# A change to a kernel

A Trainium2 kernel in raw Bass. Each change is traced through the code before it is run; then its result is given, and at the end why.

## The inputs

The reference program's inputs, by name, type and shape:

~~~text
x: float32 [64, 64, 1024]
itok_B_78_3631: int32 [64]
L0_cond_log_dt: float32 [64]
L0_cond_C: float32 [64, 64, 2]
L0_cond_log_A_real: float32 [64, 64]
L0_cond_A_imag: float32 [64, 64]
L0_cond_D: float32 [64]
L0_ffn_w_gate: float32 [2752, 1024]
L0_ffn_w_up: float32 [2752, 1024]
L0_ffn_w_down: float32 [1024, 2752]
~~~

## The kernel

This version passes the check below. Parts that the changes do not touch are left out, as marked.

~~~python
import math
from contextlib import ExitStack
import concourse.bass as bass
from concourse import mybir
ALU = mybir.AluOpType
ACT = mybir.ActivationFunctionType
F32 = mybir.dt.float32
F32R = mybir.dt.float32r
BF16 = mybir.dt.bfloat16
I32 = mybir.dt.int32
X = mybir.AxisListType.X
P = 128
QMAX = 127.0
S_MIN = 1e-8
ROUND = 1.5 * 2.0**23
def split_dims(x_shape, gate_shape):
    B, H, L = x_shape
    F = gate_shape[0]
    return dict(
        B=B, H=H, L=L, F=F,
        C=L // P,
        TILES=B * H // P,
        FC=-(-F // P),
        KROW=L + P,
    )
# ... lines 26 to 35 left out
def long_filters(nc, d, log_dt, C, log_A_real, A_imag, D, lengths, k_rev, ident, ones, identb, rounder, mask):
    H, B, L, NC = d["H"], d["B"], d["L"], d["C"]
    N = log_A_real.shape[1]
    H2 = H // 2
    R = 32
    Q = L // R
    assert N == 64 and 2 * N == P and Q == R
    with ExitStack() as ctx:
        def sb(name, shape, dt=F32):
            return ctx.enter_context(nc.sbuf_tensor(name, shape, dt))
        def sem(name):
            return ctx.enter_context(nc.semaphore(name))
# ... lines 48 to 55 left out
        cols = sb("cols", [P, 4, H2])
# ... lines 57 to 74 left out
        ps_cols = ctx.enter_context(nc.psum_tensor("ps_cols", [P, 4, H2], F32))
        HB = 512 // R
        ps_k = [ctx.enter_context(nc.psum_tensor(f"ps_k{b}", [R, HB, R], F32)) for b in range(H // HB)]
# ... lines 78 to 94 left out
        def _(sp):
            sp.dma_start(logs[:, 0:P], log_A_real.rearrange("(a b) n -> a (b n)", b=2)).then_inc(loaded, 16)
            sp.dma_start(logs[:, P:P + 2], log_dt.rearrange("(a b) -> a b", b=2)).then_inc(loaded, 16)
            sp.dma_start(a_im[:], A_imag.rearrange("(a b) n -> a (b n)", b=2)).then_inc(loaded, 16)
            sp.dma_start(c_in[:], C.rearrange("(a b) n two -> a (b n) two", b=2)).then_inc(loaded, 16)
            sp.dma_start(d_row[:], D.rearrange("(a h) -> a h", a=1)).then_inc(d_loaded, 16)
            sp.dma_start(len_i[:], lengths.rearrange("(a b) -> a b", a=1).to_broadcast([P, B])).then_inc(len_loaded, 16)
            sp.wait_ge(consts_ready, 1)
            sp.dma_start(k_rev[:, L:L + P], zeros[:]).then_inc(k_stored, 16)
            sp.wait_ge(k_copied, len(ps_k))
            for hp in range(2):
                sp.dma_start(k_rev[hp:H:2, 0:L].rearrange("a (q r) -> q a r", r=R), k_sb[:, hp]).then_inc(k_stored, 16)
            sp.wait_ge(k_stored, 48)
        @block.gpsimd
        def _(pool):
            pool.memset(ident[:], 0.0).then_inc(const_step, 1)
            pool.memset(last_one[:], 0.0).then_inc(const_step, 1)
            pool.memset(d_rows[:], 0.0)
            pool.memset(zeros[:], 0.0)
            pool.memset(ones[:], 1.0)
            pool.memset(rounder[:], ROUND)
            pool.iota(power_i[:, 0, :], [[-R, R]], base=R * (Q - 1), channel_multiplier=0)
            pool.iota(power_i[:, 1, :], [[-1, R]], base=R - 1, channel_multiplier=0)
            pool.iota(place_i[:], [[P, NC]], base=P - 1, channel_multiplier=-1)
            pool.wait_ge(const_step, 2)
            pool.affine_select(out=ident[:], in_=ident[:], compare_op=ALU.not_equal, fill=1.0, base=0,
                               pattern=[[-1, P]], channel_multiplier=1).then_inc(const_step, 1)
            pool.affine_select(out=last_one[:], in_=last_one[:], compare_op=ALU.not_equal, fill=1.0,
                               base=-(R - 1), pattern=[[1, R]], channel_multiplier=0).then_inc(const_step, 1)
            pool.wait_ge(const_step, 3)
            pool.tensor_copy(identb[:], ident[:]).then_inc(consts_ready, 1)
        @block.vector
        def _(dve):
            def tick(ins):
                count[0] += 1
                ins.then_inc(dve_step, 1)
                dve.wait_ge(dve_step, count[0])
            dve.wait_ge(loaded, 64)
# ... lines 133 to 228 left out
            for b in range(len(ps_k)):
                dve.wait_ge(k_done, b + 1)
                first = b // 2 * HB
                dve.tensor_copy(k_sb[:, b % 2, first:first + HB, :], ps_k[b][:]).then_inc(k_copied, 1)
        @block.scalar
        def _(act):
            act.wait_ge(dve_step, reached["half"])
            act.activation(small[:, 10, :], small[:, 3, :], ACT.Sin).then_inc(act_small, 1)
            act.activation(small[:, 11, :], small[:, 3, :], ACT.Sin, scale=0.5).then_inc(act_small, 1)
            act.activation(small[:, 5, :], small[:, 1, :], ACT.Tanh, scale=0.5).then_inc(act_small, 1)
            flat = "p k h r -> p (k h r)"
            act.wait_ge(dve_step, reached["decay"])
            act.activation(decay[:].rearrange(flat), decay[:].rearrange(flat), ACT.Exp).then_inc(act_big, 1)
            act.wait_ge(dve_step, reached["phase"])
            act.activation(sine[:].rearrange(flat), phase[:].rearrange(flat), ACT.Sin).then_inc(act_big, 1)
            act.activation(cosine[:].rearrange(flat), phase[:].rearrange(flat), ACT.Sin, scale=0.5).then_inc(act_big, 1)
        @block.tensor
        def _(pe):
            pe.wait_ge(consts_ready, 1)
            pe.wait_ge(dve_step, reached["small"])
            for k, src in enumerate((1, 2, 14, 15)):
                last = pe.transpose(ps_cols[:, k, :], small[:, src, :], ident[0:H2, 0:H2])
            last.then_inc(cols_done, 1)
            pe.wait_ge(dve_step, reached["tables"])
            for b in range(len(ps_k)):
                hp, first = b % 2, b // 2 * HB
                rows = slice(N * hp, N * hp + N)
                pe.matmul(ps_k[b][:], last_one[:], d_rows[0:1, hp, first:first + HB, :], start=True, stop=False,
                          skip_group_check=True).then_inc(d_added, 1)
                pe.wait_ge(d_added, b + 1)
                for j in range(HB):
                    pe.matmul(ps_k[b][:, j, :], high_re[rows, first + j, :], cosine[rows, 1, first + j, :],
                              start=False, stop=False, skip_group_check=True)
                    last = pe.matmul(ps_k[b][:, j, :], high_im[rows, first + j, :], sine[rows, 1, first + j, :],
                                     start=False, stop=True, skip_group_check=True)
                last.then_inc(k_done, 1)
def convolve_and_pack(nc, d, x, w_gate, w_up, w_down, k_rev, xq_dram, s_dram, ident, ones, identb, rounder, mask,
                      wgu, wd, sx_all):
    B, H, L, F, NC, TILES, FC, KROW = (d[k] for k in ("B", "H", "L", "F", "C", "TILES", "FC", "KROW"))
    GU_ITERS = FC
    DOWN_TILES = L // P
    DOWN_FIRST = GU_ITERS
    WEIGHT_ITERS = GU_ITERS + DOWN_TILES
    GU_UNITS = 2 * GU_ITERS
    BATCHES = -(-FC // NC)
    assert WEIGHT_ITERS <= TILES and BATCHES == 3 and F % 64 == 0 and FC % 2 == 0
    with ExitStack() as ctx:
        def sb(name, shape, dt=F32):
            return ctx.enter_context(nc.sbuf_tensor(name, shape, dt))
        def psum(name, shape, dt=F32):
            return ctx.enter_context(nc.psum_tensor(name, shape, dt))
        def sem(name):
            return ctx.enter_context(nc.semaphore(name))
        w_f32 = sb("w_f32", [P, 2 * F])
        w_int = sb("w_int", [P, F], BF16)
        w_inv = sb("w_inv", [P, 2, 2])
        w_max = sb("w_max", [P, 2])
        w_s = sb("w_s", [P, 2])
        s_cols = sb("s_cols", [P, GU_UNITS + DOWN_TILES])
        s_rows = sb("s_rows", [GU_UNITS + DOWN_TILES, P])
# ... lines 289 to 303 left out
        ps_w = [psum(f"ps_w{j}", [P, NC, P], BF16) for j in range(2)]
        ps_m = psum("ps_m", [P, P])
# ... lines 306 to 308 left out
        w_loaded = [sem(f"w_loaded{j}") for j in range(4)]
        down_loaded = [sem(f"down_loaded{j}") for j in range(2)]
# ... lines 311 to 325 left out
        w_step = sem("w_step")
        w_inv_ready = sem("w_inv_ready")
        w_rounded = sem("w_rounded")
        w_int_ready = sem("w_int_ready")
        w_turned = sem("w_turned")
        w_placed = sem("w_placed")
        s_turned = sem("s_turned")
        s_copied = sem("s_copied")
        s_stored = sem("s_stored")
        def row_of(i):
            return min(P * i, F - P) if isinstance(i, int) else P * i
        stage = ["gu"]
        def gate_stage(i):
            return i < GU_ITERS if isinstance(i, int) else stage[0] == "gu"
        def has(i, end):
            return not isinstance(i, int) or i < end
        def slot(par, u):
            return slice((2 * par + u) * L, (2 * par + u + 1) * L)
        def down_cols(k):
            return slice(k * L, min(F, (k + 1) * L))
        def pieces(i, k):
            return 2 * i + k if gate_stage(i) else BATCHES * i + (GU_UNITS - BATCHES * DOWN_FIRST) + k
        def run(eng, body, between=lambda: None):
            body(0, 0)
            body(1, 1)
            stage[0] = "gu"
            with eng.Fori(2, GU_ITERS - 5, 2) as i:
                body(i, 0)
                body(i + 1, 1)
            for i in range(GU_ITERS - 4, GU_ITERS):
                body(i, i % 2)
            between()
            stage[0] = "down"
            with eng.Fori(DOWN_FIRST, WEIGHT_ITERS - 3, 2) as i:
                body(i, 0)
                body(i + 1, 1)
            for i in range(WEIGHT_ITERS - 2, TILES):
                body(i, i % 2)
        block = ctx.enter_context(nc.Block())
        @block.sync
        def _(sp):
            def load_t(i, hh):
                src = bass.AP(tensor=k_rev.tensor, offset=(2 * i + hh) * KROW, ap=[[1, P], [1, L]])
                sp.dma_start(t_raw[:, hh, :], src).then_inc(t_loaded[hh], 16)
            def load_x(i):
                for hh in range(2):
                    sp.dma_start(x_rows[hh * B:(hh + 1) * B, :],
                                 x[:, bass.ds(2 * i + hh, 1), :].squeeze(1)).then_inc(x_loaded, 16)
            def load_gu(i, par, u):
                sp.dma_start(w_f32[:, slot(par, u)], (w_gate, w_up)[u][bass.ds(row_of(i), P), :]).then_inc(
                    w_loaded[2 * par + u], 16)
            def load_down(i, par):
                sp.dma_start(w_f32[:, par * F:(par + 1) * F],
                             w_down[bass.ds((i - DOWN_FIRST) * P, P), :]).then_inc(down_loaded[par], 16)
            load_t(0, 0)
            load_x(0)
            load_t(0, 1)
            for i in range(2):
                for u in range(2):
                    load_gu(i, i, u)
# ... lines 386 to 389 left out
                load_t(1, hh)
            def body(i, par):
                if gate_stage(i):
                    if has(i, GU_ITERS - 2):
                        sp.wait_ge(w_int_ready, pieces(i, 0) + 1)
                        load_gu(i + 2, par, 0)
                elif has(i, WEIGHT_ITERS - 2):
                    sp.wait_ge(w_int_ready, pieces(i, BATCHES))
                    load_down(i + 2, par)
                if has(i, TILES - 2):
                    sp.wait_ge(x_turned, 2 * i + 4)
                    load_x(i + 2)
                    sp.wait_ge(t_lo_done, 2 * i + 3)
                    load_t(i + 2, 0)
                if gate_stage(i) and has(i, GU_ITERS - 2):
                    sp.wait_ge(w_int_ready, pieces(i, 1) + 1)
                    load_gu(i + 2, par, 1)
                if isinstance(i, int) and i == GU_ITERS - 1:
                    sp.wait_ge(w_int_ready, GU_UNITS - 1)
                    load_down(DOWN_FIRST, 0)
                    sp.wait_ge(w_int_ready, GU_UNITS)
                    load_down(DOWN_FIRST + 1, 1)
                if not isinstance(i, int) or i >= 1:
                    store_xq(i - 1)
                if has(i, TILES - 2):
                    sp.wait_ge(t_lo_done, 2 * i + 4)
                    load_t(i + 2, 1)
                if isinstance(i, int) and i == TILES - 1:
                    store_scales(1)
                    store_xq(i)
            def store_xq(i):
                sp.wait_ge(xq_ready, i + 1)
                sp.dma_start(xq_dram[bass.ds(i, 1), :, :].squeeze(0), xq[:].rearrange("p c t -> p (c t)")).then_inc(xq_stored, 16)
            def store_scales(part):
                sp.wait_ge(s_copied, part + 1)
                full = FC - 1
                if part == 0:
                    for g in range(2):
                        sp.dma_start(s_dram[g, 0:full * P].rearrange("(t p) -> t p", p=P),
                                     s_rows[g * FC:g * FC + full, :]).then_inc(s_stored, 16)
                        sp.dma_start(s_dram[g, full * P:F].rearrange("(a p) -> a p", a=1),
                                     s_rows[g * FC + full:(g + 1) * FC, P - (F - full * P):P]).then_inc(s_stored, 16)
                    sp.wait_ge(s_stored, 64)
                else:
                    sp.dma_start(s_dram[2, 0:L].rearrange("(t p) -> t p", p=P),
                                 s_rows[0:DOWN_TILES, :]).then_inc(s_stored, 16)
                    sp.wait_ge(s_stored, 80)
            run(sp, body, lambda: store_scales(0))
            sp.wait_ge(xq_stored, 16 * TILES)
        @block.gpsimd
        def _(pool):
            def split_t(i, hh):
                pool.wait_ge(t_hi_done, 2 * i + hh + 1)
                pool.tensor_tensor(t_lo[:, hh, :], t_raw[:, hh, :], t_hi[:, hh, :].bitcast(F32),
                                   ALU.subtract).then_inc(t_lo_done, 1)
            def unround(i, par, k, turned):
                if gate_stage(i):
                    pool.wait_ge(w_rounded, 2 * i + k + 1)
                    src, out = w_f32[:, slot(par, k)][:, ::-1], w_int[:, k * L:(k + 1) * L]
                else:
                    pool.wait_ge(w_rounded, i + GU_UNITS - DOWN_FIRST + 1)
                    cols = down_cols(k)
                    src, out = w_f32[:, par * F + cols.start:par * F + cols.stop], w_int[:, cols]
                if turned is not None:
                    pool.wait_ge(w_turned, turned)
                pool.tensor_tensor(out, src, rounder[:].to_broadcast([P, out.shape[1]]),
                                   ALU.subtract).then_inc(w_int_ready, 1)
            unround(0, 0, 0, None)
            split_t(0, 0)
            split_t(0, 1)
            def body(i, par):
                if has(i, TILES - 1):
                    split_t(i + 1, 0)
                if gate_stage(i):
                    unround(i, par, 1, pieces(i, 1) - 1 if not isinstance(i, int) or i >= 1 else None)
                elif has(i, WEIGHT_ITERS - 1):
                    unround(i + 1, 1 - par, 0, pieces(i, 0) + 1)
                if has(i, TILES - 1):
                    split_t(i + 1, 1)
                if gate_stage(i):
                    if has(i, GU_ITERS - 1):
                        unround(i + 1, 1 - par, 0, pieces(i, 0) + 1)
                elif has(i, WEIGHT_ITERS - 1):
                    unround(i + 1, 1 - par, 1, pieces(i, 1) + 1)
                    unround(i + 1, 1 - par, 2, pieces(i, 2) + 1)
            def first_down():
                for k in range(BATCHES):
                    unround(DOWN_FIRST, 0, k, GU_UNITS)
            run(pool, body, first_down)
        @block.scalar
        def _(act):
            def t_high(i, hh):
                act.wait_ge(t_loaded[hh], 16 * i + 16)
                if not isinstance(i, int) or i >= 1:
                    act.wait_ge(conv_done, 2 * i + hh - 1)
                act.activation(t_hi[:, hh, :], t_raw[:, hh, :], ACT.Copy).then_inc(t_hi_done, 1)
            def u_high(i, hh):
                act.wait_ge(x_turned, 2 * i + hh + 1)
                if not isinstance(i, int) or i >= 1:
                    act.wait_ge(conv_done, 2 * i + hh - 1)
                act.activation(u_hi[:, hh, :], ps_x[hh][:], ACT.Copy).then_inc(u_hi_done, 1)
            def round_gu(i, par, u):
                act.wait_ge(w_inv_ready, i + 1)
                cols = slot(par, u)
                act.activation(w_f32[:, cols], w_f32[:, cols], ACT.Copy, scale=w_inv[:, par, u:u + 1],
                               bias=ROUND).then_inc(w_rounded, 1)
            def round_down(i, par):
                act.wait_ge(w_inv_ready, i + 1)
                cols = slice(par * F, (par + 1) * F)
                act.activation(w_f32[:, cols], w_f32[:, cols], ACT.Copy, scale=w_inv[:, par, 0:1],
                               bias=ROUND).then_inc(w_rounded, 1)
            def place_w(i, par, k):
                act.wait_ge(w_turned, pieces(i, k) + 1)
                if gate_stage(i):
                    dst = wgu[:, :, bass.ds(row_of(i) + k * F, P)]
                    act.activation(dst, ps_w[k][:], ACT.Copy).then_inc(w_placed, 1)
                    return
                bank = ps_w[(BATCHES * par + k) % 2]
                cols = bass.ds((i - DOWN_FIRST) * P, P)
                whole = min(NC, F // P - NC * k)
                last = act.activation(wd[:, NC * k:NC * k + whole, cols], bank[:, 0:whole, :], ACT.Copy)
                if k == BATCHES - 1:
                    half = F % P
                    last = act.activation(wd[0:half, FC - 1, cols], bank[0:half, whole, :], ACT.Copy)
                last.then_inc(w_placed, 1)
            round_gu(0, 0, 0)
# ... lines 516 to 519 left out
            round_gu(0, 0, 1)
            def body(i, par):
                if gate_stage(i):
                    if not isinstance(i, int) or i >= 1:
                        place_w(i - 1, 1 - par, 1)
                elif has(i, WEIGHT_ITERS - 1):
                    round_down(i + 1, 1 - par)
                if has(i, TILES - 1):
                    u_high(i + 1, 0)
                    t_high(i + 1, 0)
                if gate_stage(i):
                    if has(i, GU_ITERS - 1):
                        round_gu(i + 1, 1 - par, 0)
                elif has(i, WEIGHT_ITERS):
                    place_w(i, par, 0)
                    place_w(i, par, 1)
                if gate_stage(i):
                    place_w(i, par, 0)
                if has(i, TILES - 1):
                    u_high(i + 1, 1)
                    t_high(i + 1, 1)
                if gate_stage(i):
                    if has(i, GU_ITERS - 1):
                        round_gu(i + 1, 1 - par, 1)
                elif has(i, WEIGHT_ITERS):
                    place_w(i, par, 2)
                if isinstance(i, int) and i == WEIGHT_ITERS - 1:
                    act.wait_ge(s_stored, 64)
                    act.wait_ge(s_turned, 2)
                    act.activation(s_rows[0:DOWN_TILES, :], ps_m[0:DOWN_TILES, :], ACT.Copy).then_inc(s_copied, 1)
            def first_down():
                place_w(GU_ITERS - 1, (GU_ITERS - 1) % 2, 1)
                act.wait_ge(s_turned, 1)
                act.activation(s_rows[0:GU_UNITS, :], ps_m[0:GU_UNITS, :], ACT.Copy).then_inc(s_copied, 1)
                round_down(DOWN_FIRST, 0)
            run(act, body, first_down)
        @block.vector
        def _(dve):
            def scale_w(i, par):
                n = 2 if gate_stage(i) else 1
                if gate_stage(i):
                    for u in range(2):
                        dve.wait_ge(w_loaded[2 * par + u], 8 * i - 8 * par + 16)
                        ins = dve.tensor_reduce(w_max[:, u:u + 1], w_f32[:, slot(par, u)], X, ALU.max,
                                                apply_absolute_value=True)
                else:
                    dve.wait_ge(down_loaded[par], 8 * (i - DOWN_FIRST) - 8 * par + 16)
                    ins = dve.tensor_reduce(w_max[:, 0:1], w_f32[:, par * F:(par + 1) * F], X, ALU.max,
                                            apply_absolute_value=True)
                ins.then_inc(w_step, 1)
                dve.wait_ge(w_step, 3 * i + 1)
                dve.tensor_scalar(w_s[:, 0:n], w_max[:, 0:n], 1.0 / QMAX, S_MIN, ALU.mult, ALU.max).then_inc(w_step, 1)
                dve.wait_ge(w_step, 3 * i + 2)
                if not isinstance(i, int) or i >= 2:
                    rounded = 2 * i - 2 if gate_stage(i) or (isinstance(i, int) and i < DOWN_FIRST + 2) else i + GU_UNITS - DOWN_FIRST - 1
                    if isinstance(i, int) and i >= DOWN_FIRST:
                        rounded = GU_UNITS if i < DOWN_FIRST + 2 else rounded
                    dve.wait_ge(w_rounded, rounded)
                dve.reciprocal(w_inv[:, par, 0:n], w_s[:, 0:n]).then_inc(w_inv_ready, 1)
                if gate_stage(i):
                    kept = s_cols[:, 0:GU_UNITS].rearrange("p (u t) -> p t u", u=2)[:, bass.ds(i, 1), :].squeeze(1)
                else:
                    kept = s_cols[:, bass.ds(i + GU_UNITS - DOWN_FIRST, 1)]
                dve.tensor_copy(kept, w_s[:, 0:n]).then_inc(w_step, 1)
                dve.wait_ge(w_step, 3 * i + 3)
            def u_low(i, hh):
                dve.wait_ge(u_hi_done, 2 * i + hh + 1)
                dve.tensor_tensor(u_lo[:, hh, :], ps_x[hh][:], u_hi[:, hh, :].bitcast(F32),
                                  ALU.subtract).then_inc(u_lo_done, 1)
            def mask_y(i, par, hh):
                if hh == 0 and (not isinstance(i, int) or i >= 2):
                    dve.wait_ge(xq_ready, i - 1)
                dve.wait_ge(conv_done, 2 * i + hh + 1)
                dve.tensor_tensor(y[:, par, :, hh, :], ps_y[hh][:], mask[:], ALU.mult).then_inc(y_masked, 1)
            def scale_y(i):
                dve.wait_ge(max_turned, i + 1)
                dve.tensor_reduce(t_max[:], ps_m[:], X, ALU.max).then_inc(scale_step, 1)
                dve.wait_ge(scale_step, 4 * i + 1)
                dve.tensor_scalar(t_s[:], t_max[:], 1.0 / QMAX, S_MIN, ALU.mult, ALU.max).then_inc(scale_step, 1)
                dve.wait_ge(scale_step, 4 * i + 2)
                dve.reciprocal(t_inv[:], t_s[:]).then_inc(scale_step, 1)
                dve.tensor_copy(sx_all[:, bass.ds(i, 1)], t_s[:]).then_inc(scale_step, 1)
                dve.wait_ge(scale_step, 4 * i + 4)
                dve.tensor_scalar(diag[:], ident[:], t_inv[:], None, ALU.mult).then_inc(diag_ready, 1)
            def max_y(i, par):
                dve.wait_ge(y_masked, 2 * i + 2)
                dve.tensor_reduce(y_max[:], y[:, par].rearrange("p c h b -> p (h b) c"), X, ALU.max,
                                  apply_absolute_value=True).then_inc(y_max_done, 1)
            def quantise_y(i, par):
                dve.wait_ge(inv_spread, i + 1)
                v = y[:, par].rearrange("p c h b -> p c (h b)")
                dve.tensor_tensor(v, v, ps_i[:].unsqueeze(1).to_broadcast([P, NC, P]), ALU.mult).then_inc(y_scaled, 1)
                dve.wait_ge(y_scaled, i + 1)
                if not isinstance(i, int) or i >= 1:
                    dve.wait_ge(xq_stored, 16 * i)
                dve.tensor_scalar(xq[:], v, ROUND, ROUND, ALU.add, ALU.subtract).then_inc(xq_ready, 1)
            scale_w(0, 0)
            for hh in range(2):
                u_low(0, hh)
            scale_w(1, 1)
            def body(i, par):
                mask_y(i, par, 0)
                if not isinstance(i, int) or i >= 1:
                    scale_y(i - 1)
                if has(i, TILES - 1):
                    u_low(i + 1, 0)
                if has(i, TILES) and (not isinstance(i, int) or i >= 1):
                    quantise_y(i - 1, 1 - par)
                mask_y(i, par, 1)
                max_y(i, par)
                if has(i, TILES - 1):
                    u_low(i + 1, 1)
                if has(i, WEIGHT_ITERS - 2) and not (isinstance(i, int) and GU_ITERS - 2 <= i < GU_ITERS):
                    scale_w(i + 2, par)
            def first_down():
                for i in range(DOWN_FIRST, DOWN_FIRST + 2):
                    scale_w(i, i % 2)
            run(dve, body, first_down)
            scale_y(TILES - 1)
            quantise_y(TILES - 1, (TILES - 1) % 2)
        @block.tensor
        def _(pe):
            def await_x(i, hh):
                pe.wait_ge(x_loaded, 32 * i + 32)
# ... lines 644 to 664 left out
            def turn_w(i, par, k):
                m = pieces(i, k)
                pe.wait_ge(w_int_ready, m + 1)
                if not isinstance(i, int) or m >= 2:
                    pe.wait_ge(w_placed, m - 1)
                if gate_stage(i):
                    bank, start, stop = ps_w[k], k * L, (k + 1) * L
                else:
                    cols = down_cols(k)
                    bank, start, stop = ps_w[(BATCHES * par + k) % 2], cols.start, cols.stop
                for c, f in enumerate(range(start, stop, P)):
                    width = min(P, stop - f)
                    last = pe.transpose(bank[0:width, c, :], w_int[:, f:f + width], identb[:])
                last.then_inc(w_turned, 1)
            def turn_max(i):
                pe.wait_ge(y_max_done, i + 1)
                pe.transpose(ps_m[:], y_max[:], ident[:]).then_inc(max_turned, 1)
            def spread_inv(i):
                pe.wait_ge(diag_ready, i + 1)
                pe.matmul(ps_i[:], ones[:], diag[:], start=True, stop=True).then_inc(inv_spread, 1)
            def turn_scales(first, n, at, steps):
                pe.wait_ge(diag_ready, at)
                pe.wait_ge(w_step, steps)
                pe.transpose(ps_m[0:n, :], s_cols[:, first:first + n], ident[:]).then_inc(s_turned, 1)
            pe.wait_ge(x_loaded, 32)
            for hh in range(2):
                turn_x(0, hh)
            def body(i, par):
                last_one = isinstance(i, int) and i == TILES - 1
                for hh in range(2):
                    convolve(i, hh)
                    if not last_one:
                        await_x(i + 1, hh)
                    if not isinstance(i, int) or i >= 1:
                        if hh == 0:
                            turn_max(i - 1)
                        else:
                            spread_inv(i - 1)
                    if not last_one:
                        turn_x(i + 1, hh)
                    if has(i, WEIGHT_ITERS):
                        turn_w(i, par, hh if gate_stage(i) else 2 * hh)
                        if hh == 0 and not gate_stage(i):
                            turn_w(i, par, 1)
                if isinstance(i, int) and i == GU_ITERS - 1:
                    turn_scales(0, GU_UNITS, i, 3 * GU_ITERS)
                if isinstance(i, int) and i == WEIGHT_ITERS - 1:
                    turn_scales(GU_UNITS, DOWN_TILES, i, 3 * WEIGHT_ITERS)
                    pe.wait_ge(s_copied, 2)
            run(pe, body, lambda: pe.wait_ge(s_copied, 1))
            turn_max(TILES - 1)
            spread_inv(TILES - 1)
def feed_forward(nc, d, x, out, xq_dram, s_dram, identb, rounder, wgu, wd, sx_all):
    B, H, L, F, NC, TILES, FC = (d[k] for k in ("B", "H", "L", "F", "C", "TILES", "FC"))
    W = 512
    PAIRS = -(-F // W)
    HALVES = L // W
    assert PAIRS == 6 and HALVES == 2 and TILES % 2 == 0
    def piece(j):
        return slice(j * W, min(F, (j + 1) * W))
# ... lines 725 to 727 left out
    with ExitStack() as ctx:
        def sb(name, shape, dt=F32):
            return ctx.enter_context(nc.sbuf_tensor(name, shape, dt))
        def psum(name, shape, dt=F32):
            return ctx.enter_context(nc.psum_tensor(name, shape, dt))
        def sem(name):
            return ctx.enter_context(nc.semaphore(name))
# ... lines 735 to 769 left out
        out_ready = sem("out_ready")
        def run(eng, body):
            body(0, 0)
            body(1, 1)
            with eng.Fori(2, TILES - 3, 2) as t:
                body(t, 0)
                body(t + 1, 1)
            for t in range(TILES - 2, TILES):
                body(t, t % 2)
# ... lines 779 to 782 left out
        def _(sp):
            def load_xq(t, par):
                sp.dma_start(xq[:, par].rearrange("p c t -> p (c t)"), xq_dram[bass.ds(t, 1), :, :].squeeze(0)).then_inc(xq_loaded[par], 16)
            def load_res(t):
                for hh in range(2):
                    sp.dma_start(res[hh * B:(hh + 1) * B, :], x[:, bass.ds(2 * t + hh, 1), :].squeeze(1)).then_inc(res_loaded, 16)
            def store(t):
                sp.wait_ge(out_ready, HALVES * t + HALVES)
                for hh in range(2):
                    sp.dma_start(out[:, bass.ds(2 * t + hh, 1), :].squeeze(1), res[hh * B:(hh + 1) * B, :]).then_inc(out_stored, 16)
            load_xq(0, 0)
            for k, dst in enumerate((s_gate, s_up)):
                sp.dma_start(dst[:], s_dram[k:k + 1, 0:F].to_broadcast([P, F])).then_inc(scales_loaded, 16)
            load_xq(1, 1)
            sp.dma_start(s_down[:], s_dram[2:3, 0:L].to_broadcast([P, L])).then_inc(scales_loaded, 16)
            load_res(0)
            def body(t, par):
                if later(t, 2):
                    store(t - 2)
                    sp.wait_ge(out_stored, 32 * t - 32)
                    load_res(t - 1)
                if not isinstance(t, int) or t + 2 < TILES:
                    sp.wait_ge(gu_done, 2 * PAIRS * t + 2 * PAIRS)
                    load_xq(t + 2, par)
            run(sp, body)
            for t in (TILES - 2, TILES - 1):
                store(t)
                sp.wait_ge(out_stored, 32 * t + 32)
                if t + 1 < TILES:
                    load_res(t + 1)
        @block.tensor
        def _(pe):
            def gate_up(t, par, j):
                cols = piece(j)
                n = cols.stop - cols.start
                for k, (bank, first) in enumerate(((ps_g[j % 2], 0), (ps_u[j % 2], F))):
                    if later(t, 1) or j >= 2:
                        pe.wait_ge(gu_scaled, 2 * PAIRS * t + 2 * j + k - 3)
                    for c in range(NC):
                        last = pe.matmul(bank[:, 0:n], xq[:, par, c, :],
                                         wgu[:, NC - 1 - c, first + cols.start:first + cols.stop],
                                         start=(c == 0), stop=(c == NC - 1))
                    last.then_inc(gu_done, 1)
            def turn_h(t, j):
                m = PAIRS * t + j
                pe.wait_ge(h_int_ready, m + 1)
                if later(t, 1) or j >= 2:
                    pe.wait_ge(h_placed, m - 1)
                for k, (c, f, width) in enumerate(chunks(j)):
                    last = pe.transpose(ps_t[j % 2][0:width, k, :], h_int[:, f:f + width], identb[:])
                last.then_inc(h_turned, 1)
            def down(t):
                pe.wait_ge(h_placed, PAIRS * t + PAIRS)
                for o in range(HALVES):
                    if later(t, 1):
                        pe.wait_ge(out_ready, HALVES * t - HALVES + o + 1)
                    for c in range(FC):
                        width = min(P, F - c * P)
                        last = pe.matmul(ps_o[o][:], h_t[0:width, c, :], wd[0:width, c, o * W:(o + 1) * W],
                                         start=(c == 0), stop=(c == FC - 1))
                    last.then_inc(down_done, 1)
            def body(t, par):
                pe.wait_ge(xq_loaded[par], (8 * t + 16) if par == 0 else (8 * t + 8))
                for j in range(PAIRS):
                    gate_up(t, par, j)
                    if later(t, 1) and 2 <= j < 5:
                        turn_h(t - 1, 2 * j - 4)
                        turn_h(t - 1, 2 * j - 3)
                if later(t, 1):
                    down(t - 1)
            run(pe, body)
            for j in range(PAIRS):
                turn_h(TILES - 1, j)
            down(TILES - 1)
        @block.vector
        def _(dve):
# ... lines 859 to 867 left out
            def product(t, par, j):
# ... lines 869 to 872 left out
                dve.wait_ge(gu_scaled, 2 * m + 2)
                dve.tensor_tensor(h[:, par, cols], g_buf[:, j % 2, 0:n], u_buf[:, j % 2, 0:n], ALU.mult).then_inc(h_ready, 1)
                dve.wait_ge(h_ready, m + 1)
                dve.tensor_reduce(h_max[:, par, j:j + 1], h[:, par, cols], X, ALU.max,
                                  apply_absolute_value=True).then_inc(h_maxed, 1)
            def scale_h(t, par):
                dve.wait_ge(h_maxed, PAIRS * t + PAIRS)
                dve.tensor_reduce(h_top[:], h_max[:, par, :], X, ALU.max).then_inc(h_scale, 1)
                dve.wait_ge(h_scale, 2 * t + 1)
                dve.tensor_scalar(h_s[:, par:par + 1], h_top[:], 1.0 / QMAX, S_MIN, ALU.mult, ALU.max).then_inc(h_scale, 1)
                dve.wait_ge(h_scale, 2 * t + 2)
                dve.reciprocal(h_inv[:, par:par + 1], h_s[:, par:par + 1]).then_inc(h_inv_ready, 1)
            def finish(t, par):
                dve.wait_ge(res_loaded, 32 * t + 32)
                for o in range(HALVES):
# ... lines 888 to 891 left out
                    dve.wait_ge(down_scaled, HALVES * t + o + 1)
                    dve.tensor_tensor(res[:, cols], ps_o[o][:], res[:, cols], ALU.add).then_inc(out_ready, 1)
            def body(t, par):
                for j in range(PAIRS):
                    scale(t, j)
                    if j >= 1:
                        product(t, par, j - 1)
                    if j == 1 and later(t, 2):
                        finish(t - 2, par)
                product(t, par, PAIRS - 1)
                scale_h(t, par)
# ... lines 903 to 906 left out
        def _(act):
            def silu(t, j):
                n = piece(j).stop - piece(j).start
                act.wait_ge(gu_scaled, 2 * PAIRS * t + 2 * j + 1)
                act.activation(g_buf[:, j % 2, 0:n], g_buf[:, j % 2, 0:n], ACT.Silu).then_inc(silu_done, 1)
            def round_h(t, par, j):
                cols = piece(j)
                if j == 0:
                    act.wait_ge(h_inv_ready, t + 1)
                act.activation(h[:, par, cols], h[:, par, cols], ACT.Copy, scale=h_inv[:, par:par + 1],
                               bias=ROUND).then_inc(h_rounded, 1)
            def place_h(t, j):
                act.wait_ge(h_turned, PAIRS * t + j + 1)
                if j == 0 and later(t, 1):
                    act.wait_ge(down_done, HALVES * t)
                whole = [c for c in chunks(j) if c[2] == P]
                c0 = whole[0][0]
                last = act.activation(h_t[:, c0:c0 + len(whole), :], ps_t[j % 2][:, 0:len(whole), :], ACT.Copy)
                for c, _, width in chunks(j)[len(whole):]:
                    last = act.activation(h_t[0:width, c, :], ps_t[j % 2][0:width, len(whole), :], ACT.Copy)
                last.then_inc(h_placed, 1)
            def body(t, par):
                for j in range(PAIRS):
                    if later(t, 1) and j < 3:
                        round_h(t - 1, 1 - par, 2 * j)
                        round_h(t - 1, 1 - par, 2 * j + 1)
                    silu(t, j)
                    if later(t, 1) and 2 <= j < 5:
                        place_h(t - 1, 2 * j - 4)
                        place_h(t - 1, 2 * j - 3)
            run(act, body)
            for j in range(PAIRS):
                round_h(TILES - 1, 1, j)
            for j in range(PAIRS):
                place_h(TILES - 1, j)
        @block.gpsimd
        def _(pool):
            def unround(t, par, j):
                m = PAIRS * t + j
                pool.wait_ge(h_rounded, m + 1)
                if later(t, 1):
                    pool.wait_ge(h_turned, m - PAIRS + 1)
                n = piece(j).stop - piece(j).start
                pool.tensor_tensor(h_int[:, piece(j)], h[:, par, piece(j)], rounder[:].to_broadcast([P, n]),
                                   ALU.subtract).then_inc(h_int_ready, 1)
            def body(t, par):
                for j in range(PAIRS):
                    unround(t, par, j)
            run(pool, body)
def build(nc, x, lengths, log_dt, C, log_A_real, A_imag, D, w_gate, w_up, w_down, out):
    d = split_dims(x.shape, w_gate.shape)
    k_rev = nc.dram_tensor("k_rev", [d["H"], d["KROW"]], F32).ap()
    xq_dram = nc.dram_tensor("xq_dram", [d["TILES"], P, d["L"]], BF16).ap()
    s_dram = nc.dram_tensor("s_dram", [3, d["F"]], F32).ap()
    with ExitStack() as ctx:
        def sb(name, shape, dt=F32):
            return ctx.enter_context(nc.sbuf_tensor(name, shape, dt))
# ... lines 964 to 968 left out
        with ExitStack() as early:
            ident = early.enter_context(nc.sbuf_tensor("ident", [P, P], F32))
            ones = early.enter_context(nc.sbuf_tensor("ones", [P, P], F32))
            mask = early.enter_context(nc.sbuf_tensor("mask", [P, d["C"], d["B"]], BF16))
# ... lines 973 to 976 left out
_INS = ["x", "itok_B_78_3631", "L0_cond_log_dt", "L0_cond_C", "L0_cond_log_A_real", "L0_cond_A_imag", "L0_cond_D",
        "L0_ffn_w_gate", "L0_ffn_w_up", "L0_ffn_w_down"]
def kernel(**inputs):
# ... lines 980 to 985 left out
    for name in _INS:
        a = _np.ascontiguousarray(inputs[name])
        arrays[f"in_{name}"] = a
        args.append(nc.dram_tensor(f"in_{name}", a.shape, _mybir.dt.from_np(a.dtype), kind="ExternalInput").ap())
    out = nc.dram_tensor("out_x", arrays["in_x"].shape, _mybir.dt.float32, kind="ExternalOutput").ap()
# ... lines 991 to 994 left out
~~~

## The check

Each version is built for the chip and then run in the instruction-level simulator with its race detector on. The run must end, and the outputs must be finite and agree with the reference within bounds. A version can fail by a data race, a semaphore race, a deadlock, NaN or inf, wrong values, a read of memory that it has not written, or a refusal by the build. The simulator fills memory that was never written with NaN and refuses most reads of bytes that still belong to an earlier tile.

## Change 1, to the kernel above

~~~diff
--- before.py
+++ after.py
@@ -267,7 +267,7 @@
     B, H, L, F, NC, TILES, FC, KROW = (d[k] for k in ("B", "H", "L", "F", "C", "TILES", "FC", "KROW"))
     GU_ITERS = FC
     DOWN_TILES = L // P
-    DOWN_FIRST = GU_ITERS
+    DOWN_FIRST = GU_ITERS + 1
     WEIGHT_ITERS = GU_ITERS + DOWN_TILES
     GU_UNITS = 2 * GU_ITERS
     BATCHES = -(-FC // NC)
@@ -340,7 +340,16 @@
         def has(i, end):
             return not isinstance(i, int) or i < end
         def slot(par, u):
-            return slice((2 * par + u) * L, (2 * par + u + 1) * L)
+            start = par * (2 * F - 2 * L) + u * L
+            return slice(start, start + L)
+        def down_slot(par):
+            return (par + DOWN_FIRST) % 2
+        def down_half(par):
+            return slice(down_slot(par) * F, (down_slot(par) + 1) * F)
+        def down_stage(i):
+            return DOWN_FIRST <= i < WEIGHT_ITERS if isinstance(i, int) else stage[0] == "down"
+        def weight_turn(i):
+            return i if gate_stage(i) else i - (DOWN_FIRST - GU_ITERS)
         def down_cols(k):
             return slice(k * L, min(F, (k + 1) * L))
         def pieces(i, k):
@@ -352,13 +361,13 @@
             with eng.Fori(2, GU_ITERS - 5, 2) as i:
                 body(i, 0)
                 body(i + 1, 1)
-            for i in range(GU_ITERS - 4, GU_ITERS):
+            for i in range(GU_ITERS - 4, DOWN_FIRST):
                 body(i, i % 2)
             between()
             stage[0] = "down"
             with eng.Fori(DOWN_FIRST, WEIGHT_ITERS - 3, 2) as i:
-                body(i, 0)
-                body(i + 1, 1)
+                body(i, DOWN_FIRST % 2)
+                body(i + 1, 1 - DOWN_FIRST % 2)
             for i in range(WEIGHT_ITERS - 2, TILES):
                 body(i, i % 2)
         block = ctx.enter_context(nc.Block())
@@ -375,8 +384,8 @@
                 sp.dma_start(w_f32[:, slot(par, u)], (w_gate, w_up)[u][bass.ds(row_of(i), P), :]).then_inc(
                     w_loaded[2 * par + u], 16)
             def load_down(i, par):
-                sp.dma_start(w_f32[:, par * F:(par + 1) * F],
-                             w_down[bass.ds((i - DOWN_FIRST) * P, P), :]).then_inc(down_loaded[par], 16)
+                sp.dma_start(w_f32[:, down_half(par)],
+                             w_down[bass.ds((i - DOWN_FIRST) * P, P), :]).then_inc(down_loaded[down_slot(par)], 16)
             load_t(0, 0)
             load_x(0)
             load_t(0, 1)
@@ -393,7 +402,7 @@
                     if has(i, GU_ITERS - 2):
                         sp.wait_ge(w_int_ready, pieces(i, 0) + 1)
                         load_gu(i + 2, par, 0)
-                elif has(i, WEIGHT_ITERS - 2):
+                elif down_stage(i) and has(i, WEIGHT_ITERS - 2):
                     sp.wait_ge(w_int_ready, pieces(i, BATCHES))
                     load_down(i + 2, par)
                 if has(i, TILES - 2):
@@ -404,11 +413,10 @@
                 if gate_stage(i) and has(i, GU_ITERS - 2):
                     sp.wait_ge(w_int_ready, pieces(i, 1) + 1)
                     load_gu(i + 2, par, 1)
-                if isinstance(i, int) and i == GU_ITERS - 1:
-                    sp.wait_ge(w_int_ready, GU_UNITS - 1)
-                    load_down(DOWN_FIRST, 0)
-                    sp.wait_ge(w_int_ready, GU_UNITS)
-                    load_down(DOWN_FIRST + 1, 1)
+                if isinstance(i, int) and GU_ITERS - 2 <= i < GU_ITERS:
+                    first = DOWN_FIRST + i - (GU_ITERS - 2)
+                    sp.wait_ge(w_int_ready, pieces(i, 1) + 1)
+                    load_down(first, first % 2)
                 if not isinstance(i, int) or i >= 1:
                     store_xq(i - 1)
                 if has(i, TILES - 2):
@@ -449,7 +457,7 @@
                 else:
                     pool.wait_ge(w_rounded, i + GU_UNITS - DOWN_FIRST + 1)
                     cols = down_cols(k)
-                    src, out = w_f32[:, par * F + cols.start:par * F + cols.stop], w_int[:, cols]
+                    src, out = w_f32[:, down_half(par)][:, cols], w_int[:, cols]
                 if turned is not None:
                     pool.wait_ge(w_turned, turned)
                 pool.tensor_tensor(out, src, rounder[:].to_broadcast([P, out.shape[1]]),
@@ -463,19 +471,16 @@
                 if gate_stage(i):
                     unround(i, par, 1, pieces(i, 1) - 1 if not isinstance(i, int) or i >= 1 else None)
                 elif has(i, WEIGHT_ITERS - 1):
-                    unround(i + 1, 1 - par, 0, pieces(i, 0) + 1)
+                    unround(i + 1, 1 - par, 0, pieces(i, 0) + 1 if down_stage(i) else GU_UNITS)
                 if has(i, TILES - 1):
                     split_t(i + 1, 1)
                 if gate_stage(i):
                     if has(i, GU_ITERS - 1):
                         unround(i + 1, 1 - par, 0, pieces(i, 0) + 1)
                 elif has(i, WEIGHT_ITERS - 1):
-                    unround(i + 1, 1 - par, 1, pieces(i, 1) + 1)
-                    unround(i + 1, 1 - par, 2, pieces(i, 2) + 1)
-            def first_down():
-                for k in range(BATCHES):
-                    unround(DOWN_FIRST, 0, k, GU_UNITS)
-            run(pool, body, first_down)
+                    unround(i + 1, 1 - par, 1, pieces(i, 1) + 1 if down_stage(i) else GU_UNITS)
+                    unround(i + 1, 1 - par, 2, pieces(i, 2) + 1 if down_stage(i) else GU_UNITS)
+            run(pool, body)
         @block.scalar
         def _(act):
             def t_high(i, hh):
@@ -494,8 +499,8 @@
                 act.activation(w_f32[:, cols], w_f32[:, cols], ACT.Copy, scale=w_inv[:, par, u:u + 1],
                                bias=ROUND).then_inc(w_rounded, 1)
             def round_down(i, par):
-                act.wait_ge(w_inv_ready, i + 1)
-                cols = slice(par * F, (par + 1) * F)
+                act.wait_ge(w_inv_ready, weight_turn(i) + 1)
+                cols = down_half(par)
                 act.activation(w_f32[:, cols], w_f32[:, cols], ACT.Copy, scale=w_inv[:, par, 0:1],
                                bias=ROUND).then_inc(w_rounded, 1)
             def place_w(i, par, k):
@@ -504,7 +509,7 @@
                     dst = wgu[:, :, bass.ds(row_of(i) + k * F, P)]
                     act.activation(dst, ps_w[k][:], ACT.Copy).then_inc(w_placed, 1)
                     return
-                bank = ps_w[(BATCHES * par + k) % 2]
+                bank = ps_w[(BATCHES * down_slot(par) + k) % 2]
                 cols = bass.ds((i - DOWN_FIRST) * P, P)
                 whole = min(NC, F // P - NC * k)
                 last = act.activation(wd[:, NC * k:NC * k + whole, cols], bank[:, 0:whole, :], ACT.Copy)
@@ -523,6 +528,8 @@
                     if not isinstance(i, int) or i >= 1:
                         place_w(i - 1, 1 - par, 1)
                 elif has(i, WEIGHT_ITERS - 1):
+                    if isinstance(i, int) and i == GU_ITERS:
+                        place_w(i - 1, 1 - par, 1)
                     round_down(i + 1, 1 - par)
                 if has(i, TILES - 1):
                     u_high(i + 1, 0)
@@ -530,7 +537,7 @@
                 if gate_stage(i):
                     if has(i, GU_ITERS - 1):
                         round_gu(i + 1, 1 - par, 0)
-                elif has(i, WEIGHT_ITERS):
+                elif down_stage(i):
                     place_w(i, par, 0)
                     place_w(i, par, 1)
                 if gate_stage(i):
@@ -541,39 +548,42 @@
                 if gate_stage(i):
                     if has(i, GU_ITERS - 1):
                         round_gu(i + 1, 1 - par, 1)
-                elif has(i, WEIGHT_ITERS):
+                elif down_stage(i):
                     place_w(i, par, 2)
+                if isinstance(i, int) and i == GU_ITERS:
+                    act.wait_ge(s_turned, 1)
+                    act.activation(s_rows[0:GU_UNITS, :], ps_m[0:GU_UNITS, :], ACT.Copy).then_inc(s_copied, 1)
                 if isinstance(i, int) and i == WEIGHT_ITERS - 1:
                     act.wait_ge(s_stored, 64)
                     act.wait_ge(s_turned, 2)
                     act.activation(s_rows[0:DOWN_TILES, :], ps_m[0:DOWN_TILES, :], ACT.Copy).then_inc(s_copied, 1)
-            def first_down():
-                place_w(GU_ITERS - 1, (GU_ITERS - 1) % 2, 1)
-                act.wait_ge(s_turned, 1)
-                act.activation(s_rows[0:GU_UNITS, :], ps_m[0:GU_UNITS, :], ACT.Copy).then_inc(s_copied, 1)
-                round_down(DOWN_FIRST, 0)
-            run(act, body, first_down)
+            run(act, body)
         @block.vector
         def _(dve):
+            def first_max(i, par):
+                dve.wait_ge(w_loaded[2 * par], 8 * i - 8 * par + 16)
+                dve.tensor_reduce(w_max[:, 0:1], w_f32[:, slot(par, 0)], X, ALU.max, apply_absolute_value=True)
             def scale_w(i, par):
                 n = 2 if gate_stage(i) else 1
                 if gate_stage(i):
-                    for u in range(2):
-                        dve.wait_ge(w_loaded[2 * par + u], 8 * i - 8 * par + 16)
-                        ins = dve.tensor_reduce(w_max[:, u:u + 1], w_f32[:, slot(par, u)], X, ALU.max,
-                                                apply_absolute_value=True)
+                    dve.wait_ge(w_loaded[2 * par + 1], 8 * i - 8 * par + 16)
+                    ins = dve.tensor_reduce(w_max[:, 1:2], w_f32[:, slot(par, 1)], X, ALU.max,
+                                            apply_absolute_value=True)
                 else:
-                    dve.wait_ge(down_loaded[par], 8 * (i - DOWN_FIRST) - 8 * par + 16)
-                    ins = dve.tensor_reduce(w_max[:, 0:1], w_f32[:, par * F:(par + 1) * F], X, ALU.max,
+                    q = down_slot(par)
+                    dve.wait_ge(down_loaded[q], 8 * (i - DOWN_FIRST) - 8 * q + 16)
+                    ins = dve.tensor_reduce(w_max[:, 0:1], w_f32[:, down_half(par)], X, ALU.max,
                                             apply_absolute_value=True)
                 ins.then_inc(w_step, 1)
-                dve.wait_ge(w_step, 3 * i + 1)
+                turn = weight_turn(i)
+                dve.wait_ge(w_step, 3 * turn + 1)
                 dve.tensor_scalar(w_s[:, 0:n], w_max[:, 0:n], 1.0 / QMAX, S_MIN, ALU.mult, ALU.max).then_inc(w_step, 1)
-                dve.wait_ge(w_step, 3 * i + 2)
+                dve.wait_ge(w_step, 3 * turn + 2)
                 if not isinstance(i, int) or i >= 2:
-                    rounded = 2 * i - 2 if gate_stage(i) or (isinstance(i, int) and i < DOWN_FIRST + 2) else i + GU_UNITS - DOWN_FIRST - 1
-                    if isinstance(i, int) and i >= DOWN_FIRST:
-                        rounded = GU_UNITS if i < DOWN_FIRST + 2 else rounded
+                    if gate_stage(i):
+                        rounded = 2 * i - 2
+                    else:
+                        rounded = GU_UNITS if isinstance(i, int) and i < DOWN_FIRST + 2 else i + GU_UNITS - DOWN_FIRST - 1
                     dve.wait_ge(w_rounded, rounded)
                 dve.reciprocal(w_inv[:, par, 0:n], w_s[:, 0:n]).then_inc(w_inv_ready, 1)
                 if gate_stage(i):
@@ -581,7 +591,7 @@
                 else:
                     kept = s_cols[:, bass.ds(i + GU_UNITS - DOWN_FIRST, 1)]
                 dve.tensor_copy(kept, w_s[:, 0:n]).then_inc(w_step, 1)
-                dve.wait_ge(w_step, 3 * i + 3)
+                dve.wait_ge(w_step, 3 * turn + 3)
             def u_low(i, hh):
                 dve.wait_ge(u_hi_done, 2 * i + hh + 1)
                 dve.tensor_tensor(u_lo[:, hh, :], ps_x[hh][:], u_hi[:, hh, :].bitcast(F32),
@@ -613,28 +623,30 @@
                 if not isinstance(i, int) or i >= 1:
                     dve.wait_ge(xq_stored, 16 * i)
                 dve.tensor_scalar(xq[:], v, ROUND, ROUND, ALU.add, ALU.subtract).then_inc(xq_ready, 1)
+            first_max(0, 0)
             scale_w(0, 0)
             for hh in range(2):
                 u_low(0, hh)
-            scale_w(1, 1)
+            first_max(1, 1)
             def body(i, par):
                 mask_y(i, par, 0)
                 if not isinstance(i, int) or i >= 1:
                     scale_y(i - 1)
                 if has(i, TILES - 1):
                     u_low(i + 1, 0)
-                if has(i, TILES) and (not isinstance(i, int) or i >= 1):
+                if gate_stage(i) and has(i, GU_ITERS - 1):
+                    scale_w(i + 1, 1 - par)
+                if not isinstance(i, int) or i >= 1:
                     quantise_y(i - 1, 1 - par)
                 mask_y(i, par, 1)
                 max_y(i, par)
                 if has(i, TILES - 1):
                     u_low(i + 1, 1)
-                if has(i, WEIGHT_ITERS - 2) and not (isinstance(i, int) and GU_ITERS - 2 <= i < GU_ITERS):
+                if gate_stage(i) and has(i, GU_ITERS - 2):
+                    first_max(i + 2, par)
+                elif not isinstance(i, int) or DOWN_FIRST - 2 <= i < WEIGHT_ITERS - 2:
                     scale_w(i + 2, par)
-            def first_down():
-                for i in range(DOWN_FIRST, DOWN_FIRST + 2):
-                    scale_w(i, i % 2)
-            run(dve, body, first_down)
+            run(dve, body)
             scale_y(TILES - 1)
             quantise_y(TILES - 1, (TILES - 1) % 2)
         @block.tensor
@@ -671,7 +683,7 @@
                     bank, start, stop = ps_w[k], k * L, (k + 1) * L
                 else:
                     cols = down_cols(k)
-                    bank, start, stop = ps_w[(BATCHES * par + k) % 2], cols.start, cols.stop
+                    bank, start, stop = ps_w[(BATCHES * down_slot(par) + k) % 2], cols.start, cols.stop
                 for c, f in enumerate(range(start, stop, P)):
                     width = min(P, stop - f)
                     last = pe.transpose(bank[0:width, c, :], w_int[:, f:f + width], identb[:])
@@ -702,14 +714,14 @@
                             spread_inv(i - 1)
                     if not last_one:
                         turn_x(i + 1, hh)
-                    if has(i, WEIGHT_ITERS):
+                    if gate_stage(i) or down_stage(i):
                         turn_w(i, par, hh if gate_stage(i) else 2 * hh)
                         if hh == 0 and not gate_stage(i):
                             turn_w(i, par, 1)
-                if isinstance(i, int) and i == GU_ITERS - 1:
+                if isinstance(i, int) and i == GU_ITERS:
                     turn_scales(0, GU_UNITS, i, 3 * GU_ITERS)
                 if isinstance(i, int) and i == WEIGHT_ITERS - 1:
-                    turn_scales(GU_UNITS, DOWN_TILES, i, 3 * WEIGHT_ITERS)
+                    turn_scales(GU_UNITS, DOWN_TILES, i, 3 * (GU_ITERS + DOWN_TILES))
                     pe.wait_ge(s_copied, 2)
             run(pe, body, lambda: pe.wait_ge(s_copied, 1))
             turn_max(TILES - 1)
~~~

### Trace

1. The hunks in order.
 - Constants: `DOWN_FIRST` becomes `GU_ITERS + 1`. The next lines are context, so `WEIGHT_ITERS = GU_ITERS + DOWN_TILES` stays.
 - Helpers: `slot` moves inside `w_f32`; `down_slot`, `down_half`, `down_stage` and `weight_turn` are new.
 - `run`: the peeled gate loop ends at `DOWN_FIRST`; the down loop takes its parity from `DOWN_FIRST % 2`.
 - SP: `load_down` uses `down_half` and `down_loaded[down_slot(par)]`; the first two down loads move to i = GU_ITERS-2 and GU_ITERS-1.
 - Pool: source by `down_half`; `first_down` goes, and the gap iteration does the first tile.
 - ACT: `round_down` waits on `weight_turn`; the bank comes from `down_slot`; `first_down` folds into i = GU_ITERS.
 - DVE: `first_max` is split out of `scale_w`; the gate `scale_w(i + 1)` moves to mid-body; `w_step` counts use `turn`.
 - PE: bank, `turn_w` guard, and the trips and counts of `turn_scales`.

2. Numbers. `HALVES == 2` gives L = 1024 and NC = 8. `PAIRS == 6`, `BATCHES == 3`, `F % 64 == 0`, an even FC and a half tile in `place_w` leave F = 2752 or 3008. Taking 2752: FC = GU_ITERS = 22, GU_UNITS = 44, DOWN_TILES = 8, DOWN_FIRST = 23 and WEIGHT_ITERS = 30. F = 3008 shifts the gate and iteration numbers by two and changes no parity.

3. Do the new `w_f32` ranges collide? Gate parity 0 holds 0..2048. Parity 1 starts at 2*2752 - 2048 = 3456 and ends at 5504, the buffer's end. Down halves are 0..2752 and 2752..5504. Tile 23 has par 1, so `down_slot` = (1+23)%2 = 0; its load at i = 20 waits for `pieces(20, 1) + 1` = 42, after which parity 0 is free, and 2752 < 3456 keeps it off parity 1. Tile 24 goes to half 1 at i = 21 after `w_int_ready` 44. Both closed by that wait.

4. Does the split `scale_w` order `w_max`? `first_max` writes column 0 without an increment, and the second reduce carries `ins.then_inc(w_step, 1)`. The Trainium skill says VectorE's queue is strict FIFO, yet also that a same-engine read after write wants a semaphore. Here the read comes after `dve.wait_ge(w_step, 3 * turn + 1)`, raised by a later instruction of that queue. The previous read of `w_max` finished before `3 * turn + 2` was passed, so overwriting it is ordered.

5. Does the moved gate scaling stall? In body(0) DVE does `u_low(1, 0)`, then `scale_w(1, 1)`; ACT does `u_high(1, 0)` and `t_high(1, 0)` before `round_gu(1, 1, 0)`, which waits for `w_inv_ready` 2. No cycle. In body(1), `scale_w(2)` waits for `w_rounded` 2, both roundings of unit 0, which ACT has already issued. `first_max(i + 2)` needs a load that SP issues after `w_int_ready` 2i+1, from Pool's previous body. Clear.

6. The gap trip i = 22. DVE at 21 runs `scale_w(23, 1)` and waits for `w_rounded` 44; at 22 it runs `scale_w(24, 0)`. ACT at 22 does `place_w(21, 1, 1)`, then `round_down(23, 1)` on `w_inv_ready` 23. Pool waits for `w_rounded` 23+44-23+1 = 45 and `w_turned` 44. PE does `turn_scales` with `diag_ready` 22 and `w_step` 66, which 22 gate turns supply; ACT's copy of `ps_m` then releases `s_copied` 1, for which PE waits before continuing. `pieces(23, 0)` = 69 + 44 - 69 = 44. These counts meet.

7. Do the down trips cover all eight tiles? The loop is `eng.Fori(DOWN_FIRST, WEIGHT_ITERS - 3, 2)` = Fori(23, 27, 2). Read as start, exclusive end, step, it gives i = 23 and 25, hence bodies 23, 24, 25, 26. The following Python loop is `range(WEIGHT_ITERS - 2, TILES)` = 28 onward. Body 27 is never emitted on any engine. Before the change, Fori(22, 27, 2) gave 22, 24 and 26, hence bodies through 27, so nothing was skipped. An inclusive end would instead give bodies 27 and 28 and then 28 again, which is no better.

8. What stops at body 28? `scale_w(i + 2, par)` on DVE last ran in body 26, for tile 28. Body 28 fails `DOWN_FIRST - 2 <= i < WEIGHT_ITERS - 2`, as 28 < 28 is false. So `w_inv_ready` tops out at 22 + 6 = 28. ACT in body 28 passes `has(28, 29)` and issues `round_down(29, 1 - par)`, which waits for `weight_turn(29) + 1` = 29. No instruction can raise it to 29. ACT stops there for good.

9. The other engines in body 28. DVE's `mask_y(28, 0, 0)` waits for `xq_ready` 27, but `quantise_y` last ran for tile 25 in body 26, so the count is 26; DVE stops too. Pool's `split_t(29, 0)` waits for `t_hi_done` 59, while `t_high` ended at tile 27 with 56. If TILES exceeds 30, SP waits for `x_turned` 60, while `turn_x` through body 26 gives at most 56. `convolve` is left out, so where PE stops is not settled, but PE increments neither `w_inv_ready` nor `xq_ready`.

10. Independently of the skipped trip, do the final counts hold? PE at i = 29 asks for `3 * (GU_ITERS + DOWN_TILES)` = 90 on `w_step`. Were body 27 present, down trips 23..29 would make seven tiles: 29 turns, 87 increments. That wait would also never be met, and the eighth `w_down` tile would never be loaded. So any reading of the Fori end leaves a hang.

11. Could a build refusal or an earlier race come first? The assertion `WEIGHT_ITERS <= TILES` is unchanged; buffer shapes do not grow; the operands are the same instructions on moved columns. Bank parity in the down trips: tile 23 starts at bank 0 with piece 44, tile 24 at bank (3+0)%2 = 1 with piece 47, alternating with the piece number, so the `w_placed, m - 1` wait still guards the bank reused two pieces later. Nothing printed through body 26 breaks.

12. Weighing. The stale `WEIGHT_ITERS` against the moved `DOWN_FIRST` is the fault. It bites on every schedule: ACT waits for 29 on a semaphore that ends at 28, and DVE for 27 on one that ends at 26. Missing wd columns or scales would give bad data only if the run could reach the feed-forward part, which it cannot. The forecast is a hang in the tail of the second stage.

Verdict before the run: it deadlocks (chance of passing: 2 in 100).

### Result

The version deadlocked.

~~~text
DeadlockException: Deadlock detected!
simulate(): machine quiescent with 7 timeline(s) still parked — deadlock:
  Core 0: DVE waits for an instruction of its own.
  The program has branches, so an instruction said to be still to come may never run.
  Core 0: DVE is stuck at I-2076 (EventSemaphore, just before kernel.py:603): xq_ready (Sem135) is 26 and must be >= 27. DVE I-2093 (TensorScalarPtr, kernel.py:625) would add 1, but comes 10 instructions after this wait, on the same engine; 4 more instructions would add to it.
  Core 0: ACT is stuck at I-1441 (Activation, kernel.py:504): w_inv_ready (Sem138) is 28 and must be >= 29. Everything found on this core that adds to it has run; DVE I-2062 (Reciprocal, kernel.py:588) is the last in program order.
  Core 0: PE is stuck at I-3378 (EventSemaphore, just before kernel.py:673): t_lo_done (Sem123) is 56 and must be >= 57. PL I-1014 (TensorTensor, kernel.py:451) would add 1, but PL is stuck at it; 5 more instructions would add to it.
  Core 0: SP is stuck at I-791 (DMACopy, kernel.py:381): x_turned (Sem124) is 56 and must be >= 60. PE I-3414 (Matmult, kernel.py:660) would add 1, but comes 34 instructions after I-3378, where PE is stuck; 5 more instructions would add to it.
  Core 0: PL is stuck at I-1014 (TensorTensor, kernel.py:451): t_hi_done (Sem122) is 56 and must be >= 59. ACT I-1447 (Activation, kernel.py:490) would add 1, but comes 4 instructions after I-1441, where ACT is stuck; 5 more instructions would add to it.
~~~

## Trying a fix

Step 10 names the fault, after steps 8 and 9: `WEIGHT_ITERS` still counts from `GU_ITERS`. The message's `w_inv_ready` 28 against 29, `xq_ready` 26 against 27 and `x_turned` 56 against 60 match their arithmetic. The end must follow `DOWN_FIRST`, restoring both body 27 and tile 30.

~~~diff
--- before.py
+++ after.py
@@ -269,5 +269,5 @@
     DOWN_TILES = L // P
     DOWN_FIRST = GU_ITERS + 1
-    WEIGHT_ITERS = GU_ITERS + DOWN_TILES
+    WEIGHT_ITERS = DOWN_FIRST + DOWN_TILES
     GU_UNITS = 2 * GU_ITERS
     BATCHES = -(-FC // NC)
~~~

`WEIGHT_ITERS` becomes 31, so Fori(23, 28, 2) emits bodies 23 to 28 and the tail starts at 29. Tiles 23 to 30 make eight: `w_inv_ready` reaches 30, `w_step` 90, `w_rounded` 52 and `w_turned` 68, as their last waits ask. The assertion needs 31 <= TILES, which the wait for `x_turned` 60 implies. The remaining risk is a race or wrong value that the hang hid, in the tail or the second stage; the printed counts show none. Chance of passing: 88 in 100.

The patched version passed the check.

The check passed, which confirms the new end, the eight down tiles and the absence of a fault hidden behind the hang; the patched version was not run on a chip. The patch cures the fault, adds no wait and keeps all of change 1. The last waits ask for the counts that the forecast gives. It left body 22, the gap trip, as it was. The stale `WEIGHT_ITERS` is named in step 12, not in step 10, which only counts what a run with body 27 would still lack. The code shows no other place that needs mending.

## Why change 1 failed

A stage's end is its start plus its number of trips. `WEIGHT_ITERS = GU_ITERS + DOWN_TILES` gave that end before the change only because `DOWN_FIRST` equalled `GU_ITERS`; the even number of trips between that start and that end also made the paired loop meet the tail. The rule follows from the code, and the result and the passing run confirm it. The waits are real semaphore waits, so a chip would hang too (not run).

The trace in hindsight. The forecast was right, and steps 7 and 8 decided it. Step 10's count holds if only body 27 is added: the integer trip i = 28 fails `has(i, WEIGHT_ITERS - 2)`, so tile 30 is neither loaded nor scaled. Its last sentence, "So any reading of the Fori end leaves a hang", is not supported: with an inclusive end, body 28 would also run with a symbolic i, which passes those guards, so tile 30 would be loaded and scaled and `w_step` would reach 90. The forecast does not rest on that sentence. The result settles the Fori end as exclusive, and the doubt over PE in step 9: it waits for `t_lo_done` 57. GU_ITERS = 22 was inferred; the message's counts fit it, and the patched version passed.

To carry over. When a change moves the start of a loop stage, recompute every bound derived from the old start, and list by hand the trips that the paired loop and its peeled tail emit, since a parity shift can drop a whole body on every engine.
